# A change to a kernel

A Trainium2 kernel in raw Bass. Each change is traced through the code before it is run; then its result is given, and at the end why.

## The inputs

From the reference program:

~~~python
kernel_name = 'mk_xattn_ffn_d1_seqx_r4_75c39f'
~~~

The reference program's inputs, by name, type and shape:

~~~text
x: float32 [8, 256, 512]
ctx_2048: float32 [8, 256, 512]
L0_xattn_theta_w: float32 [128, 256]
L0_xattn_theta_b: float32 [128]
L0_xattn_phi_w: float32 [128, 256]
L0_xattn_phi_b: float32 [128]
L0_xattn_g_w: float32 [128, 256]
L0_xattn_g_b: float32 [128]
L0_xattn_ln_gamma: float32 [128, 512]
L0_xattn_ln_beta: float32 [128, 512]
L0_xattn_out_w: float32 [256, 128]
L0_xattn_out_b: float32 [256]
L0_ffn_gate_w: float32 [32, 512]
L0_ffn_w_gate: float32 [32, 512, 192]
L0_ffn_w_up: float32 [32, 512, 192]
L0_ffn_w_down: float32 [32, 192, 512]
~~~

## The kernel

This version passes the check below. Parts that the changes do not touch are left out, as marked.

~~~python
from contextlib import ExitStack
import concourse.bass as bass
from concourse import mybir
F32 = mybir.dt.float32
ALU = mybir.AluOpType
ACT = mybir.ActivationFunctionType
AX_X = mybir.AxisListType.X
P = 128
EPS = 1e-5
TOPK = 8
LOWEST = -3.0e38
F32R = mybir.dt.float32r
BF16 = mybir.dt.bfloat16
I32 = mybir.dt.int32
def build(nc, x, ctx2, theta_w, theta_b, phi_w, phi_b, g_w, g_b, gamma, beta, out_w, out_b,
          gate_w, w_gate_up, w_down, out):
    NB, D, T = x.shape
    L = theta_w.shape[0]
    E, HC, _, I = w_gate_up.shape
    H, I = HC * P, I // 2
    U = D // P
    NG = NB * U
    TC = T // P
    I2 = I - P
    VARH_AFTER = 2
    WARM, WARM_OUT, WARM_FIRST = 20, 10, 12
# ... lines 27 to 33 stand in the diff
    NT = TOK * TOPK // P + E
    RW = H + E + 1
    LEAST = TOK * TOPK // P
    SLOTS = 8
    G = 32
    LOADS, BLOCKS = HC + 1, 16
    EARLY, ROW_BITS = SLOTS + 2, 17
    assert TOPK == SLOTS and G * HC == P
    NTX = NT + SLOTS
    SPARE = E * REGION
    assert SPARE < 1 << ROW_BITS
    GU, DN, GH = HC * 2 * I, 2 * H, HC * I
    x_v = x.rearrange("b (u p) t -> p (b u) t", p=P)
    ctx_v = ctx2.rearrange("b (u p) t -> p (b u) t", p=P)
    out_v = out[0:TOK, :].rearrange("(g p) h -> p g h", p=P)
    with ExitStack() as es:
        def sb(name, shape, dt=F32):
            return es.enter_context(nc.sbuf_tensor(name, shape, dt))
        def sem(name):
            return es.enter_context(nc.semaphore(name))
        bank = [es.enter_context(nc.psum_tensor(f"bank{i}", [P, 512], F32)) for i in range(8)]
        THETA, PHI, GPROJ, ATT = 4, 5, 6, 7
        OUTP, OUTP_LAST = (PHI, THETA), (PHI, 1)
        x_all = sb("x_all", [P, NG, T])
        ctx_all = sb("ctx_all", [P, NG, T])
        xnTb = sb("xnTb", [P, U, HC, P])
        token_no = sb("token_no", [P, NG], I32)
        ident = sb("ident", [P, P])
        mean_mat = sb("mean_mat", [P, P])
        projT = sb("projT", [P, 3, U, L])
        outT = sb("outT", [P, D])
        gateT = sb("gateT", [P, HC, E])
        th_b = sb("th_b", [P, 1])
        ph_b = sb("ph_b", [P, 1])
        gb_row = sb("gb_row", [P, L])
        o_b = sb("o_b", [P, U])
        gam = sb("gam", [P, T])
        bet = sb("bet", [P, T])
        eps = sb("eps", [P, 1])
        act_table = sb("act_table", [P, 2])
        xn1 = sb("xn1", [P, U, T])
        bn1 = sb("bn1", [P, U, 6])
        mv1 = sb("mv1", [P, U, 2])
        thX = sb("thX", [P, T])
        phX = sb("phX", [P, T])
        gX = sb("gX", [P, TC, L])
        nmax = sb("nmax", [P, TC])
        esum = sb("esum", [P, TC])
        erec = sb("erec", [P, TC])
        prob = sb("prob", [P, TC, T])
        probT = sb("probT", [P, TC, T])
        raw_proj = probT[:, 0:2, :].rearrange("p a t -> p (a t)")[:, 0:3 * D].rearrange("p (k d) -> p k d", k=3)
        raw_out = probT[:, 2, 0:U * L].rearrange("p (u l) -> p u l", u=U)
        raw_gate = probT[0:E, 3, :]
        last_rows = prob[:].rearrange("p a t -> p (a t)")[:, 0:U * RW].rearrange("p (u w) -> p u w", u=U)
        y_sb = ctx_all[:, 0:4, :]
        xg = x_all[:, 0:4, :]
        xb = x_all[:, SLOTS:SLOTS + 2, :]
        xw_rows = x_all[:, SLOTS + 2:SLOTS + 4, :].rearrange("p a f -> p (a f)")[:, 0:BLOCKS * (E + 1)]
        xw = xw_rows.rearrange("p (s w) -> p s w", s=BLOCKS)
        sil = probT[:, 0:2, 0:I]
        act = probT[:, 2:4, 0:I]
        bnO = sb("bnO", [P, 6])
        mvO = sb("mvO", [P, 2])
        mu = sb("mu", [P, 1])
        dmu = sb("dmu", [P, 1])
        vO = sb("vO", [P, 1])
        rstdh = sb("rstdh", [P, 1])
        hA = sb("hA", [P, T])
        hB = sb("hB", [P, T])
        hR = sb("hR", [P, T])
        owner, tile_in = (hA[0:1, i * NTX:(i + 1) * NTX] for i in range(2))
        row_f, gu_due = (hB[0:1, i * NTX:(i + 1) * NTX] for i in range(2))
        column_need = hB[0:1, 3 * NTX - EARLY:3 * NTX]
        raw_due, turn_cmp = xn1[0:1, 0, 0:NTX], hB[0:1, 2 * NTX:2 * NTX + NT // 4 + 1]
        is_first, in_range, down_due = (hR[0:1, i * NTX:(i + 1) * NTX] for i in range(3))
        xn2 = sb("xn2", [P, U, T])
        xn2_kept = sb("xn2_kept", [P, U, RW])
        late_rows = sb("late_rows", [P, U, RW])
        bn2 = sb("bn2", [P, U, 6])
# ... lines 114 to 198 left out
        count_done n_col_ready n_cmp_ready n_tile0_ready n_tile_ready cum_done cum_ready past_ready owner_done owner_ready
# ... lines 200 to 202 left out
        S = {n: sem(n) for n in names}
# ... lines 204 to 233 left out
        def run_tiles(eng, step):
            turns = load_turns(eng)
            for k in range(FIXED, SLOTS):
# ... lines 237 to 268 left out
        def load_xw(eng, rows, i, block):
            eng.dma_start(xw[:, bass.ds(block, 1), :].rearrange("p a w -> p (a w)"), rows[:, H:RW]).then_inc(xg_loaded[i], 16)
# ... lines 271 to 281 left out
        def column_count(k):
            return 16 * (U + sum(k < late for late in LATE))
# ... lines 284 to 303 left out
        def _(sp):
# ... lines 305 to 361 left out
            for k in range(FIXED):
# ... lines 363 to 370 left out
            for u in range(U):
                sp.wait_ge(S[f"scattered{u}"], 16 * (TOPK * (NB - 1) - LATE[u]))
# ... lines 373 to 396 left out
            for k in range(FIXED, EARLY):
# ... lines 398 to 411 left out
        def _(pool):
# ... lines 413 to 438 left out
            pool.affine_select(out=least_tiles[:], in_=ones_col[:], compare_op=ALU.not_equal, fill=float(FIXED), base=0,
# ... lines 440 to 458 left out
            for u in range(U):
                wait_apart(pool, "pool_passed", (S["first_region_padded"], 16 * NB), (S[f"slots_ready{u}"], NB - 1), (S["xn2_ready"], U * (NB - 2) + u + 1))
                for k in reversed(range(LATE[u], TOPK)):
                    scatter_column(late_rows, late_slots, u, k, S[f"scattered{u}"])
            def scatter_last(k):
                for u in range(U):
                    if k < LATE[u]:
# ... lines 466 to 472 left out
            for k in reversed(range(1, TOPK)):
                scatter_last(k)
                if k == TOPK - 3:
                    for u in range(U):
                        pool.wait_ge(S[f"scattered{u}"], 16 * (TOPK * (NB - 1) - LATE[u]))
# ... lines 478 to 484 left out
            def add_tile(sixteen, k):
# ... lines 486 to 488 left out
                if type(sixteen) is int and k < FIXED:
# ... lines 490 to 495 left out
                pool.indirect_dma_start(out=out, out_offset=bass.IndirectOffsetOnAxis(ap=xw[:, k, E:E + 1].bitcast(I32), axis=0),
# ... lines 497 to 513 left out
        def _(act_e):
# ... lines 515 to 677 left out
            def ffn(q, k):
                j = 4 * q + k
                s, o = k % 2, 1 - k % 2
                if tile_is_before(q, k, FIXED):
                    return
                read_due(j)
                gate(j, s)
                xT_hi_part(j + 2, s)
                split_act_hi(j - 1, o)
                split_gu_hi(read_bits(act_e, gu_due_reg, due_reg, 13, 0, 2 * E))
                split_down_hi(read_bits(act_e, down_due_reg, due_reg, 7, 63, E), j)
                load_coming_gu(read_bits(act_e, gu_raw_due_reg, due_reg, 0, 1, 1))
                load_coming_down(read_bits(act_e, down_raw_due_reg, due_reg, 1, 63, E))
                evac_y(j - 2, (k - 2) % 4, None if tile_is_before(q, k, 6) else 16 * (q + (k - 6) // 4 + 1))
# ... lines 692 to 695 left out
            for k in range(FIXED):
# ... lines 697 to 702 left out
            for u in range(U):
                act_e.wait_ge(S[f"scattered{u}"], 16 * (TOPK * (NB - 1) - LATE[u]))
# ... lines 705 to 714 left out
            run_quarters(act_e, turns, ffn)
# ... lines 716 to 721 left out
        def _(dve):
# ... lines 723 to 801 left out
            def step(b, old, prev, cur, nxt, nxt2):
# ... lines 803 to 818 left out
                def find_slots():
# ... lines 820 to 823 left out
                    if is_last(b):
                        dve.tensor_scalar(fixed_need[:], bank[THETA][0:1, 2 * U * E:2 * U * E + 1], float(FIXED * P), 1.0, ALU.is_lt, ALU.add).then_inc(S["fixed_rows"], 1)
# ... lines 826 to 915 left out
                if prev:
                    dve.wait_ge(S["rstd_ready"], b + 3)
                    for u in range(U):
                        if has_own_rows(b - 1):
                            normalised = sorted_rows(b - 1)[0][:, u, 0:H]
                        else:
                            wait(dve, f"xn2_kept{u}", b - 1)
                            normalised = xn2[:, u, :]
                        dve.tensor_scalar(normalised, rows_of(x_all, U * b - U + u), mv2[:, u, 0:1], rstd2[:, u:u + 1],
                                          ALU.subtract, ALU.mult).then_inc(S["xn2_ready"], 1)
                        if is_last(b) and u == 0:
                            output_variance(b + 1)
                if is_last(b):
                    normalise_output(b + 1)
                if ends:
                    sort_slots()
                    dve.wait_ge(S["key8_ready"], b - 1)
                    make_slots(b - 2, 0)
                    make_slots(b - 2, 1)
                if nxt and cur:
                    attention_stats()
                if nxt:
                    if not cur:
                        dve.wait_ge(S["vec_loaded"], 16 * 6)
                    dve.wait_ge(S["g_done"], b + 2)
                    dve.tensor_tensor(gX[:], bank[GPROJ][:].rearrange("p (s l) -> p s l", s=TC),
                                      gb_row[:].rearrange("p (a l) -> p a l", a=1).to_broadcast([P, TC, L]), ALU.add).then_inc(S["gx_ready"], 1)
                if cur and nxt:
                    mean_and_variance()
                elif ends:
                    split_first_gu_lo(1)
                    split_first_down_lo(1)
                if nxt2:
                    normalise_input(b + 2)
                if prev:
                    lg = bank[THETA][:, 0:U * E].rearrange("p (u e) -> p u e", u=U)
                    wait_apart(dve, "dve_passed", (S["logits_done"], U * b))
                    for u in range(U):
                        m = dve.max(top8[:, u, :], lg[:, u, :])
                    m.then_inc(S["top8_ready"], 1)
                    dve.wait_ge(S["top8_ready"], b)
                    wait(dve, "ez_ready", b - 1)
                    dve.tensor_tensor(zl[:], lg, top8[:, :, 0:1].to_broadcast([P, U, E]), ALU.subtract).then_inc(S["zl_ready"], 1)
                    for u in range(U):
                        m = dve.match_replace(repl[:, u, :], top8[:, u, :], lg[:, u, :], LOWEST)
                    m.then_inc(S["repl_ready"], 1)
                    dve.wait_ge(S["repl_ready"], b)
                    dve.tensor_tensor(mask[:], repl[:], lg, ALU.is_lt).then_inc(S["mask_ready"], 1)
            run_steps(dve, step)
            def block_of(q, i):
                return 4 * (q % 4) + i if type(q) is int else 4 * dve.snap(q & 3, min_val=0, max_val=3) + i
            def transpose_x(q, k):
                n, i = divmod(k, 4)
                if not tile_is_before(q, k, 2):
                    dve.wait_ge(S["xT_lo_ready"], 4 * q + k - 1)
                dve.wait_ge(xg_loaded[i], 16 * LOADS * (q + n + 1))
                dve.transpose(xb[:, i % 2, :].rearrange("p (c b t) -> p b c t", c=HC, b=HC),
                              xg[:, i, :]).then_inc(S["xT_ready"], 1)
            def xT_lo_part(j, s):
                dve.wait_ge(S["xT_hi_ready"], j + 1)
                dve.tensor_tensor(xT_lo[:, s, :], xb[:, s, :], xT_hi[:, s, :].bitcast(F32), ALU.subtract).then_inc(S["xT_lo_ready"], 1)
            def split_act_lo(j, o):
                dve.wait_ge(S["aT_hi_ready"], j + 1)
                dve.tensor_tensor(aA_lo[:, o, :], bank[4 + o][:, 0:P], aA_hi[:, o, :].bitcast(F32), ALU.subtract)
                dve.tensor_tensor(aB[I2:2 * I2, o, :], bank[4 + o][0:I2, P:2 * P], aB[0:I2, o, :].bitcast(F32), ALU.subtract).then_inc(S["aT_lo_ready"], 1)
            def gate_product(j, s, gates):
                dve.wait_ge(S["sil_ready"], j + 1)
                dve.scalar_tensor_tensor(act[:, s, :], sil[:, s, :], gates, bank[2 + s][:, I:2 * I], ALU.mult, ALU.mult).then_inc(S["act_ready"], 1)
            transpose_x(0, 0)
            dve.wait_ge(S["cum_done"], 1)
            dve.tensor_copy(cum_col[:], bank[0][0:E, 0:1]).then_inc(S["cum_ready"], 1)
            dve.wait_ge(S["cum_ready"], 1)
            dve.wait_ge(S["n_tile_ready"], 2)
            dve.tensor_tensor(cum_before[:], cum_col[:], n_tile[:], ALU.subtract).then_inc(S["cum_ready"], 1)
            dve.tensor_scalar(past[:], tile_no[:], cum_col[:], None, ALU.is_ge).then_inc(S["past_ready"], 1)
            dve.wait_ge(S["n_col_ready"], 2)
            dve.scalar_tensor_tensor(first_row[:], cum_col[:], float(-P), row_after[:], ALU.mult, ALU.add).then_inc(S["first_row_ready"], 1)
            dve.wait_ge(S["cum_ready"], 2)
            dve.wait_ge(S["first_row_ready"], 1)
            dve.tensor_copy(first_row[0:1, :], rowbase_col[0:1, :]).then_inc(S["first_row_ready"], 1)
# ... lines 996 to 1003 stand in the diff
            dve.tensor_reduce(n_turns_f[:], turn_cmp, AX_X, ALU.add).then_inc(S["turns_ready"], 1)
            dve.wait_ge(S["turns_ready"], 1)
            dve.tensor_copy(n_turns[:, 0:1], n_turns_f[:]).then_inc(S["turns_ready"], 1)
            dve.tensor_scalar(n_turns[:, 1:2], n_turns_f[:], -1.0, None, ALU.add).then_inc(S["turns_ready"], 1)
            dve.wait_ge(S["row_done"], 1)
            dve.scalar_tensor_tensor(row_f, tile_no[0:1, :], float(P), bank[0][0:1, 0:NTX], ALU.mult, ALU.add).then_inc(S["row_f_ready"], 1)
            dve.wait_ge(S["row_f_ready"], 1)
            dve.tensor_scalar(x_row[:], row_f, float(SPARE), None, ALU.min).then_inc(S["rows_ready"], 1)
            dve.wait_ge(S["owner_done"], 1)
            dve.tensor_copy(owner, bank[1][0:1, 0:NTX]).then_inc(S["owner_ready"], 1)
            dve.tensor_tensor(tile_in, tile_no[0:1, :], bank[1][0:1, NTX:2 * NTX], ALU.subtract).then_inc(S["owner_ready"], 1)
            dve.wait_ge(S["owner_ready"], 2)
            dve.tensor_scalar(column_need, owner[:, 0:EARLY], float(TOPK - 1), 1.0, ALU.min, ALU.add).then_inc(S["need_ready"], 1)
            dve.tensor_scalar(expert_of[:], owner, float(E - 1), None, ALU.min).then_inc(S["owner_ready"], 1)
            dve.wait_ge(S["need_ready"], 1)
# ... lines 1019 to 1025 stand in the diff
            dve.tensor_scalar(down_due, tile_in, 4.0, None, ALU.is_ge).then_inc(S["due_found"], 1)
            dve.scalar_tensor_tensor(raw_due, tile_in, 2.0, owner, ALU.is_ge, ALU.add).then_inc(S["due_found"], 1)
            dve.wait_ge(S["due_found"], 5)
            dve.scalar_tensor_tensor(first_tile[:], owner, float(E), is_first, ALU.is_ge, ALU.max)
            dve.scalar_tensor_tensor(gu_due, owner, 2.0, gu_due, ALU.mult, ALU.add).then_inc(S["due_found"], 1)
            dve.scalar_tensor_tensor(down_due, tile_in, 1.0, down_due, ALU.is_ge, ALU.add).then_inc(S["due_found"], 1)
            dve.scalar_tensor_tensor(in_range, owner, float(E - 3), in_range, ALU.is_le, ALU.mult).then_inc(S["due_found"], 1)
            dve.tensor_scalar(raw_due, raw_due, 2.0, float(E), ALU.add, ALU.min).then_inc(S["due_found"], 1)
            dve.wait_ge(S["due_found"], 9)
            dve.tensor_scalar(gu_due, gu_due, 1.0, float(2 * E), ALU.add, ALU.min).then_inc(S["due_found"], 1)
            dve.tensor_tensor(down_due, down_due, owner, ALU.add).then_inc(S["due_found"], 1)
            dve.tensor_tensor(is_first, is_first, in_range, ALU.mult).then_inc(S["due_found"], 1)
            dve.wait_ge(S["due_found"], 12)
            dve.tensor_scalar(down_due, down_due, float(E), None, ALU.min).then_inc(S["due_found"], 1)
            dve.scalar_tensor_tensor(raw_due, raw_due, 2.0, is_first, ALU.mult, ALU.add).then_inc(S["due_found"], 1)
            dve.wait_ge(S["due_found"], 14)
            dve.scalar_tensor_tensor(gu_due, gu_due, 64.0, down_due, ALU.mult, ALU.add).then_inc(S["due_found"], 1)
            dve.wait_ge(S["due_found"], 15)
            dve.scalar_tensor_tensor(dve_due[:], gu_due, 32.0, expert_of[:], ALU.mult, ALU.add)
            dve.scalar_tensor_tensor(act_due[:, 0:NTX - 1], gu_due[:, 1:NTX], 128.0, raw_due[:, 0:NTX - 1], ALU.mult, ALU.add).then_inc(S["tables_ready"], 1)
            due_reg, expert_reg, gu_due_reg, down_due_reg, gu_done_reg, down_done_reg = (
                dve.alloc_register(n) for n in ("due", "expert", "gu_due", "down_due", "gu_split", "down_split"))
            def split_gu_lo(gu_due, level=0):
                done = dve.snap(gu_done_reg, min_val=4, max_val=2 * E)
                with dve.If(done < gu_due):
                    wait_apart(dve, "dve_passed", (S["gu_hi_ready"], done + 1))
                    piece = dve.snap(done & 3, min_val=0, max_val=3)
                    dve.tensor_tensor(gu_lo[:, bass.ds(piece, 1), :], gu_raw[:, bass.ds(piece, 1), :],
                                      gu_hi[:, bass.ds(piece, 1), :].bitcast(F32), ALU.subtract).then_inc(S["gu_ready"], 1)
                    dve.reg_alu(gu_done_reg, gu_done_reg, 1, ALU.add)
                    if not level:
                        split_gu_lo(gu_due, 1)
            def split_down_lo(down_due):
                done = dve.snap(down_done_reg, min_val=2, max_val=E)
                with dve.If(done < down_due):
                    wait_apart(dve, "dve_passed", (S["down_hi_ready"], done + 1))
                    h = dve.snap(done & 1, min_val=0, max_val=1)
                    dve.tensor_tensor(down_lo[:, bass.ds(h, 1), :], down_raw[:, bass.ds(h, 1), :],
                                      down_hi[:, bass.ds(h, 1), :].bitcast(F32), ALU.subtract).then_inc(S["down_ready"], 1)
                    dve.reg_alu(down_done_reg, down_done_reg, 1, ALU.add)
            def ffn(q, k):
                j = 4 * q + k
                s, o = k % 2, 1 - k % 2
                if tile_is_before(q, k, FIXED):
                    return
                transpose_x(q, k + 2)
                dve.reg_load(due_reg, dve_due[0:1, bass.ds(j, 1)])
                e = read_bits(dve, expert_reg, due_reg, 0, E - 1, E - 1)
                split_gu_lo(read_bits(dve, gu_due_reg, due_reg, 11, 0, 2 * E))
                split_down_lo(read_bits(dve, down_due_reg, due_reg, 5, 63, E))
                gate_product(j, s, xw_rows[:, bass.ds((E + 1) * block_of(q, k) + e, 1)])
                xT_lo_part(j + 2, s)
                split_act_lo(j - 1, o)
            dve.wait_ge(S["tables_ready"], 1)
            dve.wait_ge(S["turns_ready"], 3)
            turns = load_turns(dve)
# ... lines 1082 to 1088 stand in the diff
                transpose_x(0, k)
                xT_lo_part(k, k % 2)
            run_quarters(dve, turns, ffn)
            split_act_lo(4 * last + 3, 1)
        @block.tensor
        def _(pe):
            pe.wait_ge(S["const_ready"], 7)
            for _ in range(12):
                pe.matmul(bank[7][:, 0:P], ident[:], mean_mat[:], start=True, stop=True)
            pe.wait_ge(S["consts_f"], 7)
            pe.wait_ge(S["proj_loaded"], 48)
            for k in range(3):
                for u in range(U):
                    m = pe.transpose(bank[k][:, u * L:(u + 1) * L], raw_proj[:, k, u * P:(u + 1) * P], ident[:])
                m.then_inc(S["wT_done"], 1)
            pe.wait_ge(S["outw_loaded"], 16)
            for u in range(U):
                m = pe.transpose(bank[3][:, u * P:(u + 1) * P], raw_out[:, u, :], ident[:])
            m.then_inc(S["wT_done"], 1)
            pe.wait_ge(S["gatew_loaded"], 16)
            for c in range(HC):
                m = pe.transpose(bank[4][:, c * E:(c + 1) * E], raw_gate[:, c * P:(c + 1) * P], ident[0:E, 0:E])
            m.then_inc(S["wT_done"], 1)
            pe.wait_ge(S["wT_ready"], 5)
            def keep_clock(n):
                for _ in range(n):
                    pe.matmul(bank[GPROJ][:, T // 2:T], gu_hi[:, 0, 0:P], gu_hi[:, 0, 0:T // 2], start=True, stop=True)
            def fill(n):
                for _ in range(n):
                    pe.matmul(bank[0][:], zero_b[:, 0:P], zero_b[:], start=True, stop=True)
            def theta(b):
                pe.wait_ge(S["batch_loaded"], 32 * b + 32)
                for u in range(U):
                    m = pe.matmul(bank[THETA][:], projT[:, 0, u, :], ctx_all[:, bass.ds(U * b + u, 1), :].rearrange("p a t -> p (a t)"),
                                  start=(u == 0), stop=(u == U - 1))
                m.then_inc(S["theta_done"], 1)
            def step(b, old, prev, cur, nxt, nxt2):
                if cur:
                    pe.wait_ge(S["theta_ready"], b + 1)
                    pe.wait_ge(S["phi_ready"], b + 1)
                    if prev:
                        pe.wait_ge(S["pt_copied"], TC * b)
                    if old:
                        pe.wait_ge(S["xnT_ready"], U * b - U)
                    for t in range(TC):
                        pe.matmul(bank[t][:], thX[:, t * P:(t + 1) * P], phX[:], start=True, stop=True).then_inc(S["scores_done"], 1)
                def mean_variance(n):
                    pe.wait_ge(S["v_ready"], n)
                    pe.matmul(bank[GPROJ][:, 0:1], mean_mat[:], vO[:], start=True, stop=True).then_inc(S["mm2_done"], 1)
                if prev and cur:
                    pe.wait_ge(S["gx_ready"], b + 1)
                    mean_variance(b)
                def count_masks():
                    pe.wait_ge(S["mask_ready"], b - 1)
                    wait(pe, "mask_sum_ready", b - 2)
                    for u in range(U):
                        pos = bank[THETA][:, (2 * U + u) * E:(2 * U + u + 1) * E]
                        pe.matmul(pos, ones_b[:], mask_sum[:], start=True, stop=False)
                        if u:
                            pe.matmul(pos, ones_b[:], mask[:, 0, :], start=False, stop=False)
                        m = pe.matmul(pos, tri[:], mask[:, u, :], start=False, stop=True)
                    m.then_inc(S["pos_done"], 1)
                ends = prev and not cur
                if old and not ends:
                    count_masks()
                if nxt:
                    if not cur:
                        theta(b + 1)
                    pe.wait_ge(S["xn1_ready"], b + 2)
                    for u in range(U):
                        m = pe.matmul(bank[PHI][:], projT[:, 1, u, :], xn1[:, u, :], start=(u == 0), stop=(u == U - 1))
                    m.then_inc(S["phi_done"], 1)
                    if prev:
                        pe.wait_ge(S["varh_ready"], b)
                    elif cur:
                        pe.wait_ge(S["gx_ready"], b + 1)
                    for s in range(TC):
                        for u in range(U):
                            m = pe.matmul(bank[GPROJ][:, s * L:(s + 1) * L], xn1[:, u, s * P:(s + 1) * P], projT[:, 2, u, :],
                                          start=(u == 0), stop=(u == U - 1))
# ... lines 1169 to 1232 left out
                        fill(FILL_LAST[1])
                        mean_variance(b + 1)
                    normalised = sorted_rows(b - 1)[0] if has_own_rows(b - 1) else xn2
                    for u in range(U):
                        pe.wait_ge(S["xn2_ready"], U * b - U + u + 1)
                        for c in range(HC):
                            m = pe.transpose(bank[2 + u][:, c * P:(c + 1) * P], normalised[:, u, c * P:(c + 1) * P], ident[:])
                        m.then_inc(S["xnT_done"], 1)
                if cur and nxt:
                    if prev:
                        fill(FILL[1])
                    mean_of_means()
                if prev:
                    for u in range(U):
                        pe.wait_ge(S["xnT_ready"], U * b - U + u + 1)
                        for c in range(HC):
                            m = pe.matmul(bank[THETA][:, u * E:(u + 1) * E], xnTb[:, u, c, :],
                                          gateT[:, c, :], start=(c == 0), stop=(c == HC - 1))
                        m.then_inc(S["logits_done"], 1)
            run_steps(pe, step)
            pe.wait_ge(S["mask_sum_ready"], NB)
            pe.matmul(bank[1][0:E, 0:1], mask_sum[:], ones_b[:, 0:1], start=True, stop=True).then_inc(S["count_done"], 1)
            pe.wait_ge(S["n_tile_ready"], 1)
            pe.matmul(bank[0][0:E, 0:1], tri_incl[:], n_tile_b[:], start=True, stop=True)
            pe.matmul(bank[1][0:1, 0:E], n_tile_b[:], tri_incl[:], start=True, stop=True).then_inc(S["cum_done"], 1)
            half_reg = [pe.alloc_register(f"half{i}") for i in range(4)]
            experts_reg = [pe.alloc_register(f"experts{i}") for i in range(4)]
            found_reg = pe.alloc_register("experts_found")
            gu_need_reg = pe.alloc_register("gu_needed")
            def transpose_act(j, o):
                pe.wait_ge(S["act_ready"], j + 1)
                pe.transpose(bank[4 + o][:, 0:P], act[:, o, 0:P], ident[:])
                pe.transpose(bank[4 + o][0:I2, P:2 * P], act[:, o, P:I], ident[:]).then_inc(S["actT_done"], 1)
            def down(j, i, first):
                s = i % 2
                experts = pe.snap(experts_reg[i], min_val=1, max_val=E)
                h = pe.snap(half_reg[i], min_val=0, max_val=1)
                pe.wait_ge(S["down_ready"], experts)
                pe.wait_ge(S["aT_lo_ready"], j + 1)
                if not first:
                    pe.wait_ge(S["y_evac"], j - 1)
                def part(w, lo, hi):
                    return w[:, bass.ds(h, 1), lo:hi].rearrange("p a i -> p (a i)")
                out_y = bank[6 + s][:]
                pe.matmul(out_y, aA_hi[:, s, :], part(down_hi, 0, H), start=True, stop=False)
                pe.matmul(out_y, aA_hi[:, s, :], part(down_lo, 0, H), start=False, stop=False)
                pe.matmul(out_y, aB[:, s, :], part(down_lo, H, DN), start=False, stop=False)
                pe.matmul(out_y, aA_lo[:, s, :], part(down_hi, 0, H), start=False, stop=False)
                pe.matmul(out_y, aB[:, s, :], part(down_hi, H, DN), start=False, stop=True).then_inc(S["y_done"], 1)
            def read_next_expert(j, i):
                pe.reg_load(found_reg, experts_next[0:1, bass.ds(j, 1)])
                pe.reg_alu(experts_reg[i], found_reg, 1, ALU.max)
                pe.reg_alu(half_reg[i], experts_reg[i], 1, ALU.add)
                pe.reg_alu(half_reg[i], half_reg[i], 1, ALU.bitwise_and)
            def ffn(eight, k):
                j = SLOTS * eight + k
                s, o, i = k % 2, 1 - k % 2, k % 4
                pe.reg_alu(gu_need_reg, experts_reg[i], 2, ALU.mult)
                h = pe.snap(half_reg[i], min_val=0, max_val=1)
                begun = j + 1 if type(j) is int else pe.snap(j + 1)
                pe.wait_ge(S["gu_ready"], pe.snap(gu_need_reg, min_val=2, max_val=2 * E))
                pe.wait_ge(S["xT_hi_ready"], begun)
                out_gu = bank[2 + s][:, 0:2 * I]
                def gate_up(w, c):
                    return gu_half(w, h)[:, :, c * 2 * I:(c + 1) * 2 * I].rearrange("p a i -> p (a i)")
                for c in range(HC):
                    pe.matmul(out_gu, xT_hi[:, s, c * P:(c + 1) * P], gate_up(gu_hi, c), start=(c == 0), stop=False)
                    pe.matmul(out_gu, xT_hi[:, s, c * P:(c + 1) * P], gate_up(gu_lo, c), start=False, stop=False)
                if not is_before(eight, k, FIXED - 1):
                    if is_before(eight, k, FIXED):
                        pe.wait_ge(S["rows_ready"], 2)
                    read_next_expert(j, (k + 1) % 4)
                if not is_before(eight, k, 1):
                    transpose_act(j - 1, o)
                pe.wait_ge(S["xT_lo_ready"], begun)
                for c in range(HC):
                    m = pe.matmul(out_gu, xT_lo[:, s, c * P:(c + 1) * P], gate_up(gu_hi, c), start=False, stop=(c == HC - 1))
                m.then_inc(S["gu_done"], 1)
                if not is_before(eight, k, 2):
                    down(j - 2, (k - 2) % 4, is_before(eight, k, 4))
            for k in range(FIXED):
                pe.reg_mov(experts_reg[k], 1)
                pe.reg_mov(half_reg[k], 0)
            pe.wait_ge(S["cum_ready"], 1)
            ffn(0, 0)
            pe.wait_ge(S["past_ready"], 2)
            pe.wait_ge(S["first_row_ready"], 2)
            pe.matmul(bank[0][0:1, 0:NTX], first_row[:], owned[:], start=True, stop=False)
            pe.matmul(bank[0][0:1, 0:NTX], spare_col[:], past[:], start=False, stop=True).then_inc(S["row_done"], 1)
            pe.wait_ge(S["cum_ready"], 3)
            pe.matmul(bank[1][0:1, 0:NTX], ones_col[:], past[:], start=True, stop=True)
            pe.matmul(bank[1][0:1, NTX:2 * NTX], n_tile[:], past[:], start=True, stop=True).then_inc(S["owner_done"], 1)
            ffn(0, 1)
            keep_clock(WARM_FIRST)
            pe.wait_ge(S["turns_ready"], 3)
            last = load_last_turn(pe)
            run_tiles(pe, ffn)
            transpose_act(4 * last + 3, 1)
            down(4 * last + 2, 2, False)
            down(4 * last + 3, 3, False)
_INS = ['x', 'ctx_2048', 'L0_xattn_theta_w', 'L0_xattn_theta_b', 'L0_xattn_phi_w', 'L0_xattn_phi_b', 'L0_xattn_g_w', 'L0_xattn_g_b',
        'L0_xattn_ln_gamma', 'L0_xattn_ln_beta', 'L0_xattn_out_w', 'L0_xattn_out_b', 'L0_ffn_gate_w', 'w_gate_up', 'w_down']
_TOKENS, _H = 8 * 256, 512
_OUTS = [((_TOKENS + P, _H), 'float32')]
def kernel(**inputs):
    import numpy as _np
    import concourse.bacc as _bacc
    from concourse import mybir as _mybir
    from concourse.bass_utils import run_bass_kernel_spmd as _run
    def by_chunk(w):
        e, h, i = w.shape
        return w.reshape(e, 4, h // P, P // 4, i).transpose(0, 2, 1, 3, 4).reshape(e, h // P, P, i)
    down = inputs['L0_ffn_w_down']
    last = down[:, P:, :]
    inputs = dict(inputs,
                  w_gate_up=_np.concatenate([by_chunk(inputs['L0_ffn_w_gate']), by_chunk(inputs['L0_ffn_w_up'])], axis=3),
                  w_down=_np.stack([down[:, :P, :], _np.concatenate([last, last], axis=1)], axis=1))
    nc = _bacc.Bacc("TRN2", target_bir_lowering=False, num_devices=1)
    arrays, args = {}, []
    for name in _INS:
        a = _np.ascontiguousarray(inputs[name])
        arrays[f"in_{name}_dram"] = a
        args.append(nc.dram_tensor(f"in_{name}_dram", a.shape, _mybir.dt.from_np(a.dtype), kind="ExternalInput").ap())
    for i, (shape, dtype) in enumerate(_OUTS):
        dt = _mybir.dt.from_np(_np.dtype(dtype))
        args.append(nc.dram_tensor(f"out_{i}_dram", shape, dt, kind="ExternalOutput").ap())
    build(nc, *args)
    r = _run(nc, [arrays], core_ids=[0])
    got = tuple(r.results[0][f"out_{i}_dram"] for i in range(len(_OUTS)))
    return got[0][:_TOKENS].reshape(8, 256, _H)
~~~

## The check

Each version is built for the chip and then run in the instruction-level simulator with its race detector on. The run must end, and the outputs must be finite and agree with the reference within bounds. A version can fail by a data race, a semaphore race, a deadlock, NaN or inf, wrong values, a read of memory that it has not written, or a refusal by the build. The simulator fills memory that was never written with NaN and refuses most reads of bytes that still belong to an earlier tile.

## Change 1, to the kernel above

~~~diff
--- before.py
+++ after.py
@@ -27,7 +27,7 @@
     SHARED = 2, 3
     FIXED = 2
     FILL, FILL_LAST = (3, 2), (2, 4)
-    LATE = 6, 6
+    LATE = 7, 7
     assert L == P and H == T
     TOK = NB * D
     REGION = P + TOK
@@ -996,8 +996,6 @@
             dve.wait_ge(S["past_ready"], 1)
             dve.scalar_tensor_tensor(owned[:], tile_no[:], cum_before[:], past[:], ALU.is_ge, ALU.subtract).then_inc(S["past_ready"], 1)
             dve.tensor_copy(cum_all[:], bank[1][0:1, 0:E]).then_inc(S["cum_ready"], 1)
-            xT_lo_part(0, 0)
-            transpose_x(0, 1)
             dve.wait_ge(S["cum_ready"], 3)
             dve.tensor_scalar(turn_cmp, tile_no[0:1, 0:NT // 4 + 1], 4.0, cum_all[:, E - 1:E], ALU.mult, ALU.is_lt).then_inc(S["turn_cmp_ready"], 1)
             dve.wait_ge(S["turn_cmp_ready"], 1)
@@ -1019,7 +1017,10 @@
             dve.scalar_tensor_tensor(early_code[:], column_need, float(1 << ROW_BITS), row_f[:, 0:EARLY], ALU.mult, ALU.add).then_inc(S["early_ready"], 1)
             dve.wait_ge(S["owner_ready"], 3)
             dve.tensor_scalar(experts_next[:, 0:NTX - 1], owner[:, 1:NTX], float(E - 1), 1.0, ALU.min, ALU.add).then_inc(S["rows_ready"], 1)
+            xT_lo_part(0, 0)
+            transpose_x(0, 1)
             xT_lo_part(1, 1)
+            gate_product(0, 0, xw[:, 0, 0:1])
             dve.tensor_scalar(is_first, tile_in, 0.0, None, ALU.is_equal).then_inc(S["due_found"], 1)
             dve.tensor_scalar(in_range, owner, 2.0, None, ALU.is_ge).then_inc(S["due_found"], 1)
             dve.tensor_scalar(gu_due, tile_in, 3.0, 1.0, ALU.min, ALU.max).then_inc(S["due_found"], 1)
@@ -1082,7 +1083,6 @@
             last = load_last_turn(dve)
             dve.reg_mov(gu_done_reg, 4)
             dve.reg_mov(down_done_reg, 2)
-            gate_product(0, 0, xw[:, 0, 0:1])
             split_act_lo(0, 0)
             gate_product(1, 1, xw[:, 1, 0:1])
             for k in range(2, 4):
~~~

### Trace

1. The hunks, in order.
- `LATE = 6, 6` becomes `7, 7`: it alters the `scattered{u}` thresholds, `column_count`, and the split between the `late_rows` scatters and `scatter_last`.
- DVE at line 996: `xT_lo_part(0, 0)` and `transpose_x(0, 1)` leave their place before the `cum_ready` 3 wait. They touch xT_lo, xb, xT_lo_ready and xT_ready.
- DVE at line 1019: both calls are inserted after the `experts_next` write, and `gate_product(0, 0, xw[:, 0, 0:1])` is inserted after `xT_lo_part(1, 1)`. The latter touches act slot 0, sil slot 0, bank 2 and act_ready.
- DVE at line 1082: the old `gate_product(0, 0, ...)` is removed.

2. LATE. NB = 8 and TOPK = 8, so `16 * (TOPK * (NB - 1) - LATE[u])` goes from 16 * 50 = 800 to 16 * 49 = 784. The Pool loop `for k in reversed(range(LATE[u], TOPK))` now issues only k = 7. Are there 49 columns to meet the wait? If the earlier batches give six times eight, that is 48, plus one is 49. The old value was 48 + 2 = 50, the same rule. `scatter_last(k)` tests `k < LATE[u]`, so k = 6 moves into it for both u. The wait inside the loop follows k = 5 = TOPK - 3.

3. Does `column_count` follow? It is `16 * (U + sum(k < late for late in LATE))`. For k = 6 it goes from 32 to 64, which matches a column that now carries two late scatters beside two others. The body of `scatter_last` and the sp waits are left out, so this stays at a consistent count with no finding.

4. Where does DVE now stand before `xT_lo_part(0, 0)`? In order, after `transpose_x(0, 0)`, it passes `cum_done` 1, `n_tile_ready` 2, `past_ready` 1, `cum_ready` 3, `turns_ready` 1, `dve.wait_ge(S["row_done"], 1)`, `row_f_ready` 1, `dve.wait_ge(S["owner_done"], 1)`, `owner_ready` 2 and 3, and `need_ready`. Before the change the call came ahead of `row_done` and `owner_done`.

5. Who increments `row_done`? The PE line `pe.matmul(bank[0][0:1, 0:NTX], spare_col[:], past[:], start=False, stop=True).then_inc(S["row_done"], 1)`. It follows, in the PE stream, `pe.wait_ge(S["cum_ready"], 1)` and `ffn(0, 0)`. `owner_done` comes later still.

6. Does `ffn(0, 0)` on PE need anything from the moved calls? With eight = 0, k = 0: j = 0, begun = 1. It waits `gu_ready` 2 and `xT_hi_ready` 1, then issues the hi matmuls. `is_before(0, 0, FIXED - 1)` skips `read_next_expert`, and `is_before(0, 0, 1)` skips `transpose_act`. Next comes `pe.wait_ge(S["xT_lo_ready"], begun)`, with no condition, value 1.

7. Could another printed instruction raise `xT_lo_ready` to 1? The printed increment is in `xT_lo_part`: `dve.tensor_tensor(xT_lo[:, s, :], ...).then_inc(S["xT_lo_ready"], 1)`. `transpose_x` counts on one increment per tile (`4 * q + k - 1`), and xT_lo slot 0 is the very operand that PE reads. The first call is `xT_lo_part(0, 0)`.

8. The cycle: PE stops in `ffn(0, 0)` at `xT_lo_ready >= 1`. DVE stops at `row_done >= 1`, ahead of `xT_lo_part(0, 0)`. PE cannot pass to the `row_done` matmul, as the wait stands earlier in its own stream. The Trainium skill's architecture overview gives each engine its own instruction stream, synchronised only through semaphores, so a blocked wait holds all that follows it. No order of the other engines frees either side.

9. Does DVE certainly reach `row_done`? `cum_done` is signalled before `ffn(0, 0)`. `turn_cmp` and the turns need only `cum_all`, read from bank 1 after `cum_done`. `past_ready` is raised by DVE. Nothing there needs `ffn(0, 0)`. Were DVE held sooner by an unseen line, `xT_lo_part(0, 0)` would still not be issued.

10. The early `gate_product(0, 0, ...)`: it waits `sil_ready` 1, which should follow `gu_done` from `ffn(0, 0)`. By itself it could be met if the low part were in time. Operands: sil in SBUF and bank 2 in PSUM, so only one tensor input is from PSUM, and the gate scalar is in SBUF. The gate's xw row was loaded before, as `transpose_x(0, 0)` waits `xg_loaded[0] >= 16 * LOADS`, if that count includes the xw load. It writes `probT[:, 2, 0:I]`, as before. `act_ready` still counts tile 0 before tile 1.

11. `transpose_x(0, 1)` skips its `xT_lo_ready` wait and needs `xg_loaded[1]`. It now comes before `xT_lo_part(1, 1)` directly, whose wait is `xT_hi_ready >= 2`, so that pair keeps its order.

12. Weighing: the LATE counts agree as far as printed, and the gate product has legal operands. The PE–DVE cycle over `xT_lo_ready` and `row_done` is certain on every schedule and comes before any output of the expert stage. The forecast is a hang.

Verdict before the run: it deadlocks (chance of passing: 2 in 100).

### Result

The version deadlocked.

~~~text
DeadlockException: Deadlock detected!
simulate(): machine quiescent with 27 timeline(s) still parked — deadlock:
  core 0 I-1274: parked on SemWait { wait: SyncWait { sync_type: semaphore, id: 207, ant_name: Some("tables_ready"), wait_mode: sem_ge_imm, wait_value: Some(1), wait_reg: None }, receive_overhead_ns: 8 }
  core 0 I-216: parked on SemWait { wait: SyncWait { sync_type: semaphore, id: 203, ant_name: Some("rows_ready"), wait_mode: sem_ge_imm, wait_value: Some(1), wait_reg: None }, receive_overhead_ns: 0 }
  core 0 I-2438: parked on SemWait { wait: SyncWait { sync_type: semaphore, id: 212, ant_name: Some("xT_ready"), wait_mode: sem_ge_imm, wait_value: Some(2), wait_reg: None }, receive_overhead_ns: 8 }
  core 0 I-5713: parked on SemWait { wait: SyncWait { sync_type: semaphore, id: 201, ant_name: Some("row_done"), wait_mode: sem_ge_imm, wait_value: Some(1), wait_reg: None }, receive_overhead_ns: 7 }
[cut]
~~~

## Trying a fix

Step 8 already found this cycle. The message shows its DVE half: I-5713 is parked on `row_done` >= 1. The wait on `xT_lo_ready` is not among the lines shown, as the message is cut. A repair can issue `xT_lo_part(0, 0)` before the `row_done` wait; its old place does so.

~~~diff
--- before.py
+++ after.py
@@ -997,4 +997,5 @@
             dve.scalar_tensor_tensor(owned[:], tile_no[:], cum_before[:], past[:], ALU.is_ge, ALU.subtract).then_inc(S["past_ready"], 1)
             dve.tensor_copy(cum_all[:], bank[1][0:1, 0:E]).then_inc(S["cum_ready"], 1)
+            xT_lo_part(0, 0)
             dve.wait_ge(S["cum_ready"], 3)
             dve.tensor_scalar(turn_cmp, tile_no[0:1, 0:NT // 4 + 1], 4.0, cum_all[:, E - 1:E], ALU.mult, ALU.is_lt).then_inc(S["turn_cmp_ready"], 1)
@@ -1018,5 +1019,4 @@
             dve.wait_ge(S["owner_ready"], 3)
             dve.tensor_scalar(experts_next[:, 0:NTX - 1], owner[:, 1:NTX], float(E - 1), 1.0, ALU.min, ALU.add).then_inc(S["rows_ready"], 1)
-            xT_lo_part(0, 0)
             transpose_x(0, 1)
             xT_lo_part(1, 1)
~~~

`xT_lo_part(0, 0)` now precedes the `row_done` wait, so PE can finish `ffn(0, 0)` and signal `row_done` and `owner_done`. The late `transpose_x(0, 1)` is first needed for tile 1, after both. The remaining risk is the early `gate_product(0, 0, ...)`: if the left-out Activation code waits for `tables_ready` before its first gate, a second deadlock appears. The unseen uses of `LATE` are a smaller risk. A pass is somewhat more likely. Chance of passing: 64 in 100.

The patched version passed the check.

The run confirms the cure: with `xT_lo_part(0, 0)` issued ahead of the `row_done` wait, the cycle is gone. It gives up that one move and keeps `LATE` at 7, 7, the late `transpose_x(0, 1)` and the early `gate_product(0, 0, ...)`. The run ended without the second deadlock that the forecast feared from left-out Activation code. Only the simulator ran the patched version, not a chip. The printed code shows no other place to mend.

## Why change 1 failed

The rule comes from the code: a wait holds everything behind it in its engine's stream, so a producer call must not stand behind a signal that its consumer issues only after waiting for that call. Before the change, `xT_lo_part(0, 0)` preceded the waits on `row_done` and `owner_done`, which kept the two streams free of a cycle.

A chip would hang too (not run): the Trainium skill's hang guide names unsatisfiable waits as a cause.

The trace in hindsight. The forecast was right, for the right cause. Steps 5 to 8 decided it, and they hold. Step 4 has a slip of order that changes nothing: the wait on `need_ready` stands between those on `owner_ready` 2 and 3, not after both. The recount agrees: 16 * 50 = 800, 16 * 49 = 784, and `column_count(6)` goes from 32 to 64. The parked `row_done` wait settles step 9's doubt whether DVE gets that far. Steps 2 and 3 rested on left-out scatter lines. Step 10 left open that `sil_ready` follows `gu_done` and that the xw load is counted. The patched version passes with `LATE` at 7, 7 and the early `gate_product(0, 0, ...)`, so neither fails the check there; the left-out lines themselves stay unread.

To carry over. When a producer call is moved later past waits in one engine's stream, find the consumer's wait for it in the other stream, and check that the signals which the passed waits need are not issued after that wait.
